# A change to a kernel

A Trainium2 kernel in Tile. Each change is traced through the code before it is run; then its result is given, and at the end why.

## The kernel

This version passes the check below. Parts that the changes do not touch are left out, as marked.

~~~python
import math
from contextlib import ExitStack
import numpy as np
import concourse.bass as bass
import concourse.tile as tile
from concourse import mybir
from concourse.masks import make_identity
from concourse._compat import with_exitstack
F32 = mybir.dt.float32
U32 = mybir.dt.uint32
I32 = mybir.dt.int32
AF = mybir.ActivationFunctionType
ALU = mybir.AluOpType
AX = mybir.AxisListType
P = 128
B, S, D = 4, 512, 128
H, DH = 8, 16
NT = S // P
NG = 2
E0, F0 = 8, 512
E1, F1 = 14, 256
INNER = 256
GROUPS = ((0, 1), (2, 3))
GT = len(GROUPS[0]) * NT
NOV = GT - 1
_COLS = {}
def _col_layout():
    at = 0
    for name, n in (
        ("ln_gamma", 1), ("ln_beta", 1), ("bq", 1), ("u", 1), ("v", 1), ("bk", NG), ("rms_w", 1),
        ("b_in", 4), ("conv_w", 6), ("conv_b", 2), ("ba", 2), ("bb", 2), ("bc", 2),
        ("gamma", 1), ("beta", 1), ("b1_0", E0 * F0 // P), ("b1_1", E1 * F1 // P),
        ("gate", E0), ("router", E1),
    ):
        _COLS[name] = (at, n)
        at += n
    return at
NCOLS = _col_layout()
W_BDQT, W_RHS, W_BDK, W_BDV, W_WO = 0, 1, 7, 9, 10
NW = 12
R_BO0, R_BV, R_BO1 = 0, 1, 2
T_LA, T_LB, T_RA, T_RB, T_PE = 0, 1, 2, 3, 4
@with_exitstack
def tile_kernel(ctx: ExitStack, tc: tile.TileContext, x, wpack, cols, rows, tabs, b2bd0, b2bd1,
                W1_0, W2_0, W_in, Wabc, Wo1, W1_1, W2_1, out):
    nc = tc.nc
    const = ctx.enter_context(tc.tile_pool(name="const", bufs=1))
    keep = ctx.enter_context(tc.tile_pool(name="keep", bufs=B))
    keep2 = ctx.enter_context(tc.tile_pool(name="keep2", bufs=2))
    small = ctx.enter_context(tc.tile_pool(name="small", bufs=3))
    psum = ctx.enter_context(tc.tile_pool(name="psum", bufs=2, space=bass.MemoryType.PSUM))
    attn_ctx = ExitStack()
    ap1 = attn_ctx.enter_context(tc.tile_pool(name="ap1", bufs=1))
    ap2 = attn_ctx.enter_context(tc.tile_pool(name="ap2", bufs=2))
    ap3 = attn_ctx.enter_context(tc.tile_pool(name="ap3", bufs=3))
    def ps(tag, name):
        return psum.tile([P, 512], F32, tag=tag, name=name)
    xs = [keep.tile([P, NT, D], F32, tag="xs", name=f"xs{b}") for b in range(B)]
    def load_x(b):
        nc.sync.dma_start(xs[b], x[b].rearrange("(n p) d -> p n d", p=P))
    load_x(0)
    colt = const.tile([P, NCOLS], F32, name="colt")
    nc.sync.dma_start(colt, cols)
    wp = ap1.tile([P, NW, P], F32, name="wp")
    nc.sync.dma_start(wp, wpack.rearrange("p (n d) -> p n d", d=P))
    tab = ap1.tile([P, NG, 5, S], F32, name="tab")
    for g in range(NG):
        nc.sync.dma_start(tab[:, g], tabs[g])
    rowt = const.tile([P, 3, D], F32, name="rowt")
# ... lines 70 to 72 left out
    b2t0 = const.tile([P, NT * D], F32, name="b2t0")
    nc.sync.dma_start(b2t0, b2bd0)
    w1t0 = const.tile([P, E0, F0], F32, name="w1t0")
    w2t0 = const.tile([P, E0, F0 // P, D], F32, name="w2t0")
# ... lines 77 to 79 left out
    wint = const.tile([P, 2 * INNER], F32, name="wint")
    nc.sync.dma_start(wint, W_in)
    wabct = const.tile([P, 3, 2, INNER], F32, name="wabct")
    for i, w in enumerate(Wabc):
        nc.sync.dma_start(wabct[:, i], w.rearrange("(c p) f -> p c f", p=P))
    wo1t = const.tile([P, 2, D], F32, name="wo1t")
    nc.sync.dma_start(wo1t, Wo1.rearrange("(c p) d -> p c d", p=P))
    def col(name, i=0):
        at = _COLS[name][0] + i
        return colt[:, at : at + 1]
    def colr(name):
        at, n = _COLS[name]
        return colt[:, at : at + n]
    ident = const.tile([P, P], F32, name="ident")
    make_identity(nc, ident)
    eps5 = const.tile([P, 1], F32, name="eps5")
    nc.gpsimd.memset(eps5, 1e-5)
    eps6 = const.tile([P, 1], F32, name="eps6")
    nc.gpsimd.memset(eps6, 1e-6)
    low = const.tile([P, P], F32, name="low")
    nc.gpsimd.memset(low, 1.0)
    nc.gpsimd.affine_select(out=low, in_=low, compare_op=ALU.is_ge, fill=0.0, base=0,
                            pattern=[[-1, P]], channel_multiplier=1)
    nxt = const.tile([P, P + 1], F32, name="nxt")
    nc.gpsimd.memset(nxt, 0.0)
    nc.gpsimd.affine_select(out=nxt, in_=nxt, compare_op=ALU.not_equal, fill=1.0, base=1,
                            pattern=[[-1, P + 1]], channel_multiplier=1)
    tri = const.tile([P, P], F32, name="tri")
    nc.gpsimd.memset(tri, 1.0)
    nc.gpsimd.affine_select(out=tri, in_=tri, compare_op=ALU.is_ge, fill=0.0, base=0,
                            pattern=[[1, P]], channel_multiplier=-1)
    ones = const.tile([P, P], F32, name="ones")
    nc.gpsimd.memset(ones, 1.0)
    def counting(name, pattern, base=0, channel_multiplier=0):
        shape = [P, *(n for _, n in pattern)]
        whole = const.tile(shape, I32, name=f"{name}i")
        nc.gpsimd.iota(whole, pattern=pattern, base=base, channel_multiplier=channel_multiplier)
        t = const.tile(shape, F32, name=name)
        nc.gpsimd.tensor_copy(t, whole)
        return t
    row = counting("row", [[0, 1]], channel_multiplier=1)
# ... lines 121 to 129 left out
    zero = const.tile([P, 3, D], F32, name="zero")
# ... lines 131 to 137 left out
    def rsqrt_of(src, n, eps, scale, name):
        root = small.tile([P, n], F32, tag=f"root{n}", name=f"root_{name}")
        nc.scalar.activation(root, src, AF.Sqrt, bias=eps, scale=scale)
        rstd = small.tile([P, n], F32, tag=f"rstd{n}", name=f"rstd_{name}")
        nc.vector.reciprocal(rstd, root)
        return rstd
    def normalize(dst, src, name):
        st = small.tile([P, NT, 6], F32, tag="st", name=f"st_{name}")
        mv = small.tile([P, NT, 2], F32, tag="mv", name=f"mv_{name}")
        for n in range(NT):
            nc.vector.bn_stats(st[:, n, :], src[:, n, :])
        for n in range(NT):
            nc.vector.bn_aggr(mv[:, n, :], st[:, n, :])
        rstd = rsqrt_of(mv[:, :, 1], NT, eps5, 1.0, name)
        for n in range(NT):
            nc.vector.tensor_scalar(dst[:, n, :], src[:, n, :], mv[:, n, 0:1], rstd[:, n : n + 1],
                                    ALU.subtract, ALU.mult)
    def transposed(src, tag, name):
        pt = ps(tag, name)
        for n in range(NT):
            nc.tensor.transpose(pt[:, n * P : (n + 1) * P], src[:, n, :], ident)
        return pt
    def over(ap, n_e):
        return ap.unsqueeze(2).to_broadcast([P, NT, n_e])
    chosen, shares, slots, extra = {}, {}, {}, {}
    def route(xT, weights, n_e, b2t, base, b, layer):
        nm = f"{layer}_{b}"
        gr, at = b // len(GROUPS[0]), b % len(GROUPS[0]) * NT
        if at == 0:
            chosen[layer, gr] = keep2.tile([P, GT, n_e], F32, tag=f"chosen{layer}", name=f"chosen{nm}")
        mine = chosen[layer, gr][:, at : at + NT, :]
        pl = ps("p3", f"pl{nm}")
        lg = pl[:, : NT * n_e].rearrange("p (n e) -> p n e", e=n_e)
        for n in range(NT):
            nc.tensor.matmul(lg[:, n, :], lhsT=xT[:, n * P : (n + 1) * P], rhs=weights, start=True, stop=True)
        mx = small.tile([P, NT], F32, tag="mx", name=f"mx{nm}")
        nc.vector.tensor_reduce(mx, lg, AX.X, ALU.max)
        eq = small.tile([P, NT, n_e], F32, tag=f"eq{n_e}", name=f"eq{nm}")
        nc.vector.tensor_tensor(eq, lg, over(mx, n_e), ALU.is_equal)
        ex = small.tile([P, NT, n_e], F32, tag=f"ex{n_e}", name=f"ex{nm}")
# ... lines 178 to 180 left out
        first = small.tile([P, NT], F32, tag="first", name=f"first{nm}")
        nc.vector.tensor_reduce(first, eq, AX.X, ALU.max)
        nc.vector.tensor_tensor(mine, eq, over(first, n_e), ALU.is_equal)
        sm = small.tile([P, NT], F32, tag="sm", name=f"sm{nm}")
        nc.vector.tensor_reduce(sm, ex, AX.X, ALU.add)
        share = keep.tile([P, NT], F32, tag=f"share{layer}", name=f"share{nm}")
        nc.vector.reciprocal(share, sm)
        shares[layer, b] = share
        w = small.tile([P, NT, 32], F32, tag="w", name=f"w{nm}")
        nc.gpsimd.memset(w, 0.0)
        nc.vector.tensor_tensor(w[:, :, :n_e], mine, over(share, n_e), ALU.mult)
        pw = ps("p3", f"pw{nm}")
        nc.tensor.transpose(pw[:, :P], w.rearrange("p n e -> p (n e)"), ident)
        wT = small.tile([P, P], F32, tag="wT", name=f"wT{nm}")
        nc.scalar.copy(wT, pw[:, :P])
        pb = ps("p3", f"pb{nm}")
        nc.tensor.matmul(pb, lhsT=wT, rhs=b2t, start=True, stop=True)
        return base, pb
    def add_b2(base, pb):
        flat = base.rearrange("p n d -> p (n d)")
        nc.vector.tensor_tensor(flat, pb, flat, ALU.add)
    def dispatch(gr, rows_of, n_e, n_f, b1, layer):
        nm = f"{layer}_{gr}"
        nf = n_f // P
        eq = chosen[layer, gr]
        cum = small.tile([P, GT + 1, n_e], F32, tag=f"cum{layer}", name=f"cum{nm}")
# ... lines 207 to 209 left out
        pc = ps("p3", f"cnt{nm}")
        nc.tensor.matmul(pc[:, :n_e], lhsT=ones, rhs=cum[:, GT, :], start=True, stop=True)
        pr_ = ps("p3", f"rank{nm}")
        flat = pr_[:, : GT * n_e]
        nc.tensor.matmul(flat, lhsT=tri, rhs=eq.rearrange("p n e -> p (n e)"), start=True, stop=False)
        nc.tensor.matmul(flat, lhsT=ones, rhs=cum[:, :GT, :].rearrange("p n e -> p (n e)"), start=False, stop=True)
        rank = flat.rearrange("p (n e) -> p n e", e=n_e)
        more = small.tile([P, n_e, NOV], F32, tag=f"more{layer}", name=f"more{nm}")
        nc.vector.tensor_tensor(more, pc[:, :n_e].unsqueeze(2).to_broadcast([P, n_e, NOV]), over_[n_e], ALU.is_gt)
        nb = small.tile([P, n_e], F32, tag=f"nb{layer}", name=f"nb{nm}")
        nc.vector.tensor_reduce(nb, more, AX.X, ALU.add)
        end = small.tile([P, n_e], F32, tag=f"end{layer}", name=f"end{nm}")
        nc.vector.tensor_tensor_scan(end, ones[:, :n_e], nb, 0.0, ALU.mult, ALU.add)
        begin = small.tile([P, n_e], F32, tag=f"begin{layer}", name=f"begin{nm}")
        nc.vector.tensor_tensor(begin, end, nb, ALU.subtract)
        jump = small.tile([P, n_e], F32, tag=f"jump{layer}", name=f"jump{nm}")
        nc.vector.scalar_tensor_tensor(jump, begin, float(P), slot1[n_e], ALU.mult, ALU.add)
        far = small.tile([P, GT, n_e], F32, tag=f"far{layer}", name=f"far{nm}")
# ... lines 228 to 232 left out
        slot = small.tile([P, GT], F32, tag="slot", name=f"slot{nm}")
        nc.vector.tensor_reduce(slot, far, AX.X, ALU.add)
        at = keep2.tile([P, GT], I32, tag=f"at{layer}", name=f"at{nm}")
# ... lines 236 to 246 left out
        past = small.tile([P, NOV, n_e], F32, tag=f"past{layer}", name=f"past{nm}")
        nc.vector.tensor_tensor(past, end.unsqueeze(1).to_broadcast([P, NOV, n_e]), block[n_e], ALU.is_le)
        who = small.tile([P, NOV], F32, tag="who", name=f"who{nm}")
        nc.vector.tensor_reduce(who, past, AX.X, ALU.add)
        nc.vector.tensor_scalar(who, who, float(n_e - 1), None, ALU.min)
        idx = keep2.tile([P, 1 + nf, NOV], I32, tag=f"idx{layer}", name=f"idx{nm}")
        nc.vector.tensor_scalar(idx[:, 0, :], who, float(P), row, ALU.mult, ALU.add)
        whole = small.tile([P, NOV], F32, tag="whole", name=f"whole{nm}")
# ... lines 255 to 258 left out
        pick = small.tile([P, NOV, n_e], F32, tag=f"past{layer}", name=f"pick{nm}")
        nc.vector.tensor_tensor(pick, ramps[n_e].unsqueeze(1).to_broadcast([P, NOV, n_e]),
                                who.unsqueeze(2).to_broadcast([P, NOV, n_e]), ALU.is_equal)
        b1x = keep2.tile([P, NOV, nf], F32, tag=f"b1x{layer}", name=f"b1x{nm}")
        all_b1 = colr(b1).rearrange("p (e c) -> p c e", c=nf)
        for c in range(nf):
            one_b1 = small.tile([P, NOV, n_e], F32, tag=f"oneb1_{layer}", name=f"oneb1_{nm}_{c}")
# ... lines 266 to 268 left out
    wq = ap1.tile([P, NG, 4, P], F32, name="wq")
    qb = ap1.tile([P, NG, 2], F32, name="qb")
    bqu = ap1.tile([P, 1], F32, name="bqu")
    bqv = ap1.tile([P, 1], F32, name="bqv")
    nc.vector.tensor_tensor(bqu, col("bq"), col("u"), ALU.add)
    nc.vector.tensor_tensor(bqv, col("bq"), col("v"), ALU.add)
    for g in range(NG):
        pw = ps("p0", f"pwq{g}")
        nc.tensor.matmul(pw[:, : 3 * P], lhsT=wp[:, W_BDQT, :],
                         rhs=wp[:, W_RHS + 3 * g : W_RHS + 3 * g + 3, :].rearrange("p n d -> p (n d)"),
                         start=True, stop=True)
        nc.vector.tensor_copy(wq[:, g, 0:3, :].rearrange("p n d -> p (n d)"), pw[:, : 3 * P])
        nc.vector.tensor_tensor(wq[:, g, 3, :], wq[:, g, 0, :], wq[:, g, 1, :], ALU.add)
        pb = ps("p1", f"pqb{g}")
        nc.tensor.matmul(pb[:, 0:1], lhsT=wp[:, W_RHS + 3 * g, :], rhs=bqu, start=True, stop=False)
        nc.tensor.matmul(pb[:, 0:1], lhsT=wp[:, W_RHS + 3 * g + 1, :], rhs=bqv, start=False, stop=True)
        nc.tensor.matmul(pb[:, 1:2], lhsT=wp[:, W_RHS + 3 * g + 2, :], rhs=bqv, start=True, stop=True)
        nc.vector.tensor_copy(qb[:, g, :], pb[:, 0:2])
    def attn_prep(b):
        xh = ap2.tile([P, NT, D], F32, tag="xh", name=f"xh{b}")
        normalize(xh, xs[b], f"a{b}")
        yield
        xnT = ap2.tile([P, S + 1], F32, tag="xnT", name=f"xnT{b}")
        nc.gpsimd.memset(xnT[:, S : S + 1], 0.0)
        pt = transposed(xh, "p3", f"pxn{b}")
        nc.scalar.activation(xnT[:, :S], pt, AF.Identity, bias=col("ln_beta"), scale=col("ln_gamma"))
        xb = ap2.tile([P, NT, D], F32, tag="xb", name=f"xb{b}")
        for n in range(NT):
            nc.gpsimd.tensor_tensor(xb[:, n, :], xs[b][:, n, :], rowt[:, R_BO0, :], ALU.add)
        QL = ap2.tile([P, NG, S], F32, tag="QL", name=f"QL{b}")
        QR = ap2.tile([P, NG, S], F32, tag="QR", name=f"QR{b}")
        K = ap2.tile([P, NG, S], F32, tag="K", name=f"K{b}")
        V = ap2.tile([P, NT, H, 2 * DH], F32, tag="V", name=f"V{b}")
        nc.gpsimd.memset(V, 0.0)
        yield
        for g in range(NG):
            for side, dst in ((0, QL), (1, QR)):
                nm = f"{b}_{g}_{side}"
                pa = ps("p3", f"pqa{nm}")
                if side == 0:
                    nc.tensor.matmul(pa, lhsT=wq[:, g, 3, :], rhs=xnT[:, 0:S], start=True, stop=True)
                else:
                    nc.tensor.matmul(pa, lhsT=wq[:, g, 0, :], rhs=xnT[:, 0:S], start=True, stop=False)
                    nc.tensor.matmul(pa, lhsT=wq[:, g, 1, :], rhs=xnT[:, 1 : S + 1], start=False, stop=True)
                t1 = ap2.tile([P, S], F32, tag="t1", name=f"t1{nm}")
                nc.vector.scalar_tensor_tensor(t1, pa, qb[:, g, 0:1], tab[:, g, T_LA + 2 * side, :], ALU.add, ALU.mult)
                pb = ps("p3", f"pqb{nm}")
                nc.tensor.matmul(pb, lhsT=wq[:, g, 2, :], rhs=xnT[:, side : S + side], start=True, stop=True)
                t2 = ap2.tile([P, S], F32, tag="t2", name=f"t2{nm}")
                nc.vector.scalar_tensor_tensor(t2, pb, qb[:, g, 1:2], tab[:, g, T_LB + 2 * side, :], ALU.add, ALU.mult)
                nc.gpsimd.tensor_tensor(dst[:, g, :], t1, t2, ALU.add)
                yield
            pk = ps("p3", f"pk{b}_{g}")
            nc.tensor.matmul(pk, lhsT=wp[:, W_BDK + g, :], rhs=xnT[:, 0:S], start=True, stop=True)
            nc.vector.scalar_tensor_tensor(K[:, g, :], pk, col("bk", g), tab[:, g, T_PE, :], ALU.add, ALU.add)
            yield
        pv = ps("p3", f"pv{b}")
        for n in range(NT):
            nc.tensor.matmul(pv[:, n * P : (n + 1) * P], lhsT=xnT[:, n * P : (n + 1) * P], rhs=wp[:, W_BDV, :],
                             start=True, stop=True)
        for n in range(NT):
            nc.vector.tensor_tensor(V[:, n, :, :DH], pv[:, n * P : (n + 1) * P].rearrange("p (h d) -> p h d", d=DH),
                                    rowt[:, R_BV, :].rearrange("p (h d) -> p h d", d=DH), ALU.add)
        prepared[b] = (QL, QR, K, V, xb)
    prepared = {}
    x1, xf_of, xfT = {}, {}, {}
    def scores(b, t, h):
        QL, QR, K, _, _ = prepared[b]
        g, j = h // 4, 32 * (h % 4)
        rows_ = slice(j, j + 32)
        q = slice(t * P, (t + 1) * P)
        nm = f"{b}_{t}_{h}"
        c0 = t * P
        main = ps("p0", f"main{nm}")
        aux = ps("p1", f"aux{nm}")
        wd = min(P + 1, S - c0)
        if t > 0:
            nc.tensor.matmul(main[:, :c0], lhsT=QL[rows_, g, q], rhs=K[rows_, g, :c0], start=True, stop=True)
        nc.tensor.matmul(main[:, c0:], lhsT=QR[rows_, g, q], rhs=K[rows_, g, c0:], start=True, stop=True)
        nc.tensor.matmul(aux[:, :P], lhsT=QL[rows_, g, q], rhs=K[rows_, g, c0 : c0 + P], start=True, stop=True)
        nc.tensor.matmul(aux[:, P : P + wd], lhsT=QL[j : j + DH, g, q], rhs=K[j : j + DH, g, c0 : c0 + wd],
                         start=True, stop=True)
        nc.vector.copy_predicated(main[:, c0 : c0 + P], low.bitcast(U32), aux[:, :P])
        nc.vector.copy_predicated(main[:, c0 : c0 + wd], nxt[:, :wd].bitcast(U32), aux[:, P : P + wd])
        nmax = small.tile([P, 1], F32, tag="nmax", name=f"nmax{nm}")
        nc.vector.tensor_reduce(nmax, main, AX.X, ALU.max, negate=True)
        pr = ap3.tile([P, S], F32, tag="pr", name=f"pr{nm}")
        sm = small.tile([P, 1], F32, tag="rowsum", name=f"rowsum{nm}")
        nc.scalar.activation(pr, main, AF.Exp, bias=nmax, accum_out=sm)
        rinv = small.tile([P, 1], F32, tag="rinv", name=f"rinv{nm}")
        nc.vector.reciprocal(rinv, sm)
        pn = ap3.tile([P, S], F32, tag="pn", name=f"pn{nm}")
        nc.gpsimd.tensor_scalar(pn, pr, rinv, 1.0, ALU.mult, ALU.mult)
        return pn
    def flip(b, t, h, pn):
        nm = f"{b}_{t}_{h}"
        ptr = ps("p2", f"ptr{nm}")
        for c in range(NT):
            nc.tensor.transpose(ptr[:, c * P : (c + 1) * P], pn[:, c * P : (c + 1) * P], ident)
        prT = ap3.tile([P, NT, P], F32, tag="prT", name=f"prT{nm}")
        nc.scalar.copy(prT.rearrange("p c q -> p (c q)"), ptr)
        return prT
    ctxs, xrs = {}, {}
    def values(b, t, h, prT):
        V = prepared[b][3]
        if h == 0:
            ctxs[b, t] = ps("p3", f"ctx{b}_{t}")
        g, j = h // 4, 32 * (h % 4)
        for c in range(NT):
            nc.tensor.matmul(ctxs[b, t][j : j + 32, g * P : (g + 1) * P], lhsT=V[:, c, h, :], rhs=prT[:, c, :],
                             start=(c == 0), stop=(c == NT - 1))
        if h == H - 1:
            project(b, t)
    def project(b, t):
        nm = f"{b}_{t}"
        xb = prepared[b][4]
        cT = ap2.tile([P, NG, P], F32, tag="cT", name=f"cT{nm}")
        nc.scalar.copy(cT.rearrange("p g q -> p (g q)"), ctxs[b, t][:, : NG * P])
        po = ps("p3", f"po{nm}")
        for g in range(NG):
            nc.tensor.matmul(po[:, :D], lhsT=cT[:, g, :], rhs=wp[:, W_WO + g, :], start=(g == 0), stop=(g == NG - 1))
        if t == 0:
            xrs[b] = ap2.tile([P, NT, D], F32, tag="xr", name=f"xr{b}")
        nc.vector.tensor_tensor(xrs[b][:, t, :], po[:, :D], xb[:, t, :], ALU.add)
    def attn_end(b):
        x1[b] = keep.tile([P, NT, D], F32, tag="x1", name=f"x1_{b}")
        normalize(x1[b], xrs[b], f"b{b}")
        ms = small.tile([P, NT], F32, tag="ms", name=f"ms{b}")
        sq = ap2.tile([P, D], F32, tag="sq", name=f"sq{b}")
        for n in range(NT):
            nc.scalar.activation(sq, x1[b][:, n, :], AF.Square, accum_out=ms[:, n : n + 1])
        rr = rsqrt_of(ms, NT, eps6, 1.0 / D, f"r{b}")
        xf = keep2.tile([P, NT, D], F32, tag="xf", name=f"xf{b}")
        xf_of[b] = xf
        for n in range(NT):
            nc.vector.tensor_scalar(xf[:, n, :], x1[b][:, n, :], rr[:, n : n + 1], None, ALU.mult)
        yield
        pt = transposed(xf, "p3", f"pxf{b}")
        xfT[b] = keep2.tile([P, S], F32, tag="xfT", name=f"xfT{b}")
        nc.scalar.activation(xfT[b], pt, AF.Identity, scale=col("rms_w"))
        yield
        after = route(xfT[b], colr("gate"), E0, b2t0, x1[b], b, 0)
        yield
        if b == GROUPS[b // len(GROUPS[0])][-1]:
            dispatch(b // len(GROUPS[0]), xf_of, E0, F0, "b1_0", 0)
        add_b2(*after)
    def drain(gen):
        for _ in gen:
            pass
    drain(attn_prep(0))
    steps = [(b, t, h) for b in range(B) for t in range(NT) for h in range(H)]
    side = []
    probs, flipped = {}, {}
    for k in range(len(steps) + 3):
        if k < len(steps):
            b, t, h = steps[k]
            if t == 1 and h == 0:
                if b > 0:
                    side.append(attn_end(b - 1))
                if b + 1 < B:
                    side.append(attn_prep(b + 1))
            probs[k] = scores(b, t, h)
        if 0 <= k - 2 < len(steps):
            flipped[k - 2] = flip(*steps[k - 2], probs.pop(k - 2))
        if k >= 3:
            values(*steps[k - 3], flipped.pop(k - 3))
        if side and next(side[0], "end") == "end":
            side.pop(0)
    for gen in side:
        drain(gen)
    drain(attn_end(B - 1))
    attn_ctx.close()
    mid = ctx.enter_context(tc.tile_pool(name="mid", bufs=2))
    one = ctx.enter_context(tc.tile_pool(name="one", bufs=1))
    dyn = ctx.enter_context(tc.tile_pool(name="dyn", bufs=3))
    late = ctx.enter_context(tc.tile_pool(name="late", bufs=B))
    b2t1 = one.tile([P, NT * D], F32, name="b2t1")
    nc.sync.dma_start(b2t1, b2bd1)
    w1t1 = one.tile([P, E1, F1], F32, name="w1t1")
    w2t1 = one.tile([P, E1, F1 // P, D], F32, name="w2t1")
# ... lines 449 to 451 left out
    x2, x3, x3T, res = {}, {}, {}, {}
    def experts(gr, layer, w1t, w2t, W1, W2, n_e, n_f, b1, func, scale):
        nf = n_f // P
        nblocks = n_e + NOV
        nm = f"{layer}_{gr}"
# ... lines 457 to 459 left out
        def take(i):
            wd = dyn.tile([P, 2 * n_f], F32, tag="wd", name=f"wd{nm}_{i}")
            parts = [(wd[:, :n_f], W1r, 0, n_e * P)]
            parts += [(wd[:, n_f + c * D : n_f + (c + 1) * D], W2r, 1 + c, n_e * n_f) for c in range(nf)]
            for to, of, k, n in parts:
                nc.gpsimd.indirect_dma_start(
                    out=to, out_offset=None, in_=of,
                    in_offset=bass.IndirectOffsetOnAxis(ap=idx[:, k, i : i + 1], axis=0),
                    bounds_check=n - 1, oob_is_err=False)
            extras[i] = wd
        def w1_of(j, fc):
            at = slice(fc * P, (fc + 1) * P)
            return w1t[:, j, at] if j < n_e else extras[j - n_e][:, at]
        def w2_of(j, fc):
            return w2t[:, j, fc, :] if j < n_e else extras[j - n_e][:, n_f + fc * D : n_f + (fc + 1) * D]
        sets = [range(k, min(k + 4, nblocks)) for k in range(0, nblocks, 4)]
        xts, ys, hs = {}, {}, {}
        def fetch(s):
            js = sets[s]
            rows_ = mid.tile([P, 4, D], F32, tag="rows", name=f"rows{nm}_{s}")
            nc.sync.dma_start(rows_[:, : len(js), :],
                              sent[layer, gr][js[0] * P : (js[-1] + 1) * P].rearrange("(n p) d -> p n d", p=P))
            pt = ps("p3", f"pxs{nm}_{s}")
            for n in range(len(js)):
                nc.tensor.transpose(pt[:, n * P : (n + 1) * P], rows_[:, n, :], ident)
            xt = mid.tile([P, 4 * P], F32, tag="xt", name=f"xt{nm}_{s}")
            if scale is None:
# ... lines 487 to 490 left out
        def up(j):
            xt = xts[j // 4]
            ph = ps(("p0", "p1")[j % 2], f"ph{nm}_{j}")
            for fc in range(nf):
                nc.tensor.matmul(ph[:, fc * P : (fc + 1) * P], lhsT=w1_of(j, fc),
                                 rhs=xt[:, j % 4 * P : (j % 4 + 1) * P], start=True, stop=True)
            hb = mid.tile([P, nf, P], F32, tag="hb", name=f"hb{nm}_{j}")
            bias = colr(b1)[:, j * nf : (j + 1) * nf] if j < n_e else b1x[:, j - n_e, :]
            nc.vector.tensor_tensor(hb, ph[:, : nf * P].rearrange("p (c t) -> p c t", t=P),
                                    bias.unsqueeze(2).to_broadcast([P, nf, P]), ALU.add)
            nc.scalar.activation(hb, hb, func)
            hs[j] = hb
        def down(j):
            hT = hs.pop(j)
            py = ps("p2", f"py{nm}_{j}")
            for fc in range(nf):
                nc.tensor.matmul(py[:, :D], lhsT=hT[:, fc, :], rhs=w2_of(j, fc), start=(fc == 0), stop=(fc == nf - 1))
            if j % 4 == 0:
                ys[j // 4] = mid.tile([P, 4, D], F32, tag="ys", name=f"ys{nm}_{j}")
            y = ys[j // 4]
            nc.vector.tensor_copy(y[:, j % 4, :], py[:, :D])
            js = sets[j // 4]
            if j == js[-1]:
                nc.sync.dma_start(made[layer, gr][js[0] * P : (j + 1) * P].rearrange("(n p) d -> p n d", p=P),
                                  y[:, : len(js), :])
# ... lines 516 to 527 left out
    def collect(b, layer, base):
        gr, at = b // len(GROUPS[0]), b % len(GROUPS[0]) * NT
        back = mid.tile([P, NT, D], F32, tag="back", name=f"back{layer}_{b}")
        for n in range(NT):
            nc.gpsimd.indirect_dma_start(
                out=back[:, n, :], out_offset=None, in_=made[layer, gr][:, :],
                in_offset=bass.IndirectOffsetOnAxis(ap=slots[layer, gr][:, at + n : at + n + 1], axis=0),
                bounds_check=n_slots[layer] * P - 1, oob_is_err=False)
        for n in range(NT):
            nc.vector.scalar_tensor_tensor(base[:, n, :], back[:, n, :], shares[layer, b][:, n : n + 1],
                                           base[:, n, :], ALU.mult, ALU.add)
    def recurrence(b):
        xh = mid.tile([P, NT, D], F32, tag="gxh", name=f"gxh{b}")
        normalize(xh, x2[b], f"g{b}")
        xb = mid.tile([P, NT, D], F32, tag="gxb", name=f"gxb{b}")
        nc.vector.scalar_tensor_tensor(xb, x2[b], 2.0, rowt[:, R_BO1, :].unsqueeze(1).to_broadcast([P, NT, D]),
                                       ALU.mult, ALU.add)
        yield
        pt = transposed(xh, "p3", f"pgx{b}")
        xnT = mid.tile([P, S], F32, tag="gxnT", name=f"gxnT{b}")
        nc.vector.tensor_scalar(xnT, pt, col("gamma"), col("beta"), ALU.mult, ALU.add)
        yield
        pp = one.tile([P, 2, S + 2], F32, tag="pp", name=f"pp{b}")
        cv = one.tile([P, 2, S], F32, tag="cv", name=f"cv{b}")
        sg = one.tile([P, 2, S], F32, tag="sg", name=f"sg{b}")
        u = one.tile([P, 2, S], F32, tag="u", name=f"u{b}")
        for i in range(2):
            nc.gpsimd.memset(pp[:, i, 0:2], 0.0)
            pj = ps("p3", f"pj{b}_{i}")
            nc.tensor.matmul(pj, lhsT=wint[:, i * P : (i + 1) * P], rhs=xnT, start=True, stop=True)
            nc.vector.tensor_scalar(pp[:, i, 2:], pj, col("b_in", i), None, ALU.add)
            nc.vector.tensor_scalar(cv[:, i, :], pp[:, i, 2:], col("conv_w", 3 * i + 2), col("conv_b", i),
                                    ALU.mult, ALU.add)
            for k in (1, 0):
                nc.vector.scalar_tensor_tensor(cv[:, i, :], pp[:, i, k : k + S], col("conv_w", 3 * i + k),
                                               cv[:, i, :], ALU.mult, ALU.add)
        yield
        for i in range(2):
            pj = ps("p3", f"pg{b}_{i}")
            nc.tensor.matmul(pj, lhsT=wint[:, (2 + i) * P : (3 + i) * P], rhs=xnT, start=True, stop=True)
            nc.scalar.activation(sg[:, i, :], pj, AF.Sigmoid, bias=col("b_in", 2 + i))
            nc.scalar.activation(u[:, i, :], cv[:, i, :], AF.Sigmoid)
            nc.vector.tensor_tensor(u[:, i, :], u[:, i, :], cv[:, i, :], ALU.mult)
# ... lines 571 to 573 left out
        for k, (name, func) in enumerate((("ba", AF.Sigmoid), ("bb", AF.Sigmoid), ("bc", AF.Tanh))):
            gt = one.tile([P, 2, S], F32, tag=f"gt{k}", name=f"gt{k}_{b}")
            for i in range(2):
                pa = ps("p3", f"pa{k}_{b}_{i}")
                for kc in range(2):
                    nc.tensor.matmul(pa, lhsT=wabct[:, k, kc, i * P : (i + 1) * P], rhs=u[:, kc, :],
                                     start=(kc == 0), stop=(kc == 1))
                nc.scalar.activation(gt[:, i, :], pa, func, bias=col(name, i))
            gates.append(gt)
        ga, gb, gc = gates
        for i in range(2):
            nc.vector.tensor_tensor(gb[:, i, :], gb[:, i, :], u[:, i, :], ALU.mult)
            nc.vector.tensor_tensor_scan(cv[:, i, :], ga[:, i, :], gb[:, i, :], 0.0, ALU.mult, ALU.add)
            nc.vector.tensor_tensor(gc[:, i, :], gc[:, i, :], cv[:, i, :], ALU.mult)
            nc.vector.tensor_tensor(gc[:, i, :], gc[:, i, :], u[:, i, :], ALU.add)
        yield
        po = ps("p3", f"pgo{b}")
        for n in range(NT):
            for kc in range(2):
                nc.tensor.matmul(po[:, n * P : (n + 1) * P], lhsT=gc[:, kc, n * P : (n + 1) * P], rhs=wo1t[:, kc, :],
                                 start=(kc == 0), stop=(kc == 1))
        flat = xb.rearrange("p n d -> p (n d)")
        nc.vector.tensor_tensor(flat, po, flat, ALU.add)
        x3[b] = keep.tile([P, NT, D], F32, tag="x1", name=f"x3_{b}")
        normalize(x3[b], xb, f"h{b}")
        yield
        pt = transposed(x3[b], "p3", f"px3{b}")
        x3T[b] = keep2.tile([P, S], F32, tag="xfT", name=f"x3T{b}")
        nc.vector.tensor_copy(x3T[b], pt)
        yield
        after = route(x3T[b], colr("router"), E1, b2t1, res[b], b, 1)
# ... lines 605 to 608 left out
    def layer0_end(b):
        collect(b, 0, x1[b])
        x2[b] = keep.tile([P, NT, D], F32, tag="xs", name=f"x2_{b}")
        normalize(x2[b], x1[b], f"c{b}")
    def layer1_end(b):
        collect(b, 1, res[b])
        normalize(res[b], res[b], f"d{b}")
        nc.sync.dma_start(out[b].rearrange("(n p) d -> p n d", p=P), res[b])
    for gr in range(len(GROUPS)):
        experts(gr, 0, w1t0, w2t0, W1_0, W2_0, E0, F0, "b1_0", AF.Silu, col("rms_w"))
    for gr, batches in enumerate(GROUPS):
        for b in batches:
            layer0_end(b)
        for b in batches:
            res[b] = late.tile([P, NT, D], F32, tag="res", name=f"res{b}")
# ... lines 624 to 652 left out
def _lay_out(i):
# ... lines 654 to 658 left out
    def put(name, a):
        at, n = _COLS[name]
        cols[:, at : at + n] = np.asarray(a).reshape(n, P).T
# ... lines 662 to 676 left out
    put("bq", np.tile(i["L0_attn_bq"], H))
# ... lines 678 to 690 left out
    rows = np.stack([i["L0_attn_bo"], np.tile(i["L0_attn_bv"], H), i["L1_attn_bo"]]).reshape(1, 3 * D)
    def by_tile(b2):
        o = np.zeros((NT, 32, NT, D), f4)
        for n in range(NT):
            o[n, : b2.shape[0], n] = b2
        return o.reshape(P, NT * D)
# ... lines 697 to 704 left out
def kernel(**inputs):
# ... lines 706 to 710 left out
    for name, v in _lay_out(inputs).items():
        v = np.ascontiguousarray(v)
        arrays[f"in_{name}_dram"] = v
        a[name] = nc.dram_tensor(f"in_{name}_dram", v.shape, mybir.dt.from_np(v.dtype), kind="ExternalInput").ap()
    o = nc.dram_tensor("out_0_dram", (B, S, D), F32, kind="ExternalOutput").ap()
# ... lines 716 to 722 left out
~~~

## The check

Each version is built for the chip and then run in the instruction-level simulator with its race detector on. The run must end, and the outputs must be finite and agree with the reference within bounds. A version can fail by a data race, a semaphore race, a deadlock, NaN or inf, wrong values, a read of memory that it has not written, or a refusal by the build. The simulator fills memory that was never written with NaN and refuses most reads of bytes that still belong to an earlier tile. Tile gives a tile its slot at its first write; tiles of one tag take their slots in the order in which the code first writes them, while other ready work may be reordered; a deadlock over slots is found when the kernel is built.

## Change 1, to the kernel above

~~~diff
--- before.py
+++ after.py
@@ -50,11 +50,12 @@
     small = ctx.enter_context(tc.tile_pool(name="small", bufs=3))
     psum = ctx.enter_context(tc.tile_pool(name="psum", bufs=2, space=bass.MemoryType.PSUM))
     attn_ctx = ExitStack()
+    psum_a = attn_ctx.enter_context(tc.tile_pool(name="psum_a", bufs=1, space=bass.MemoryType.PSUM))
     ap1 = attn_ctx.enter_context(tc.tile_pool(name="ap1", bufs=1))
     ap2 = attn_ctx.enter_context(tc.tile_pool(name="ap2", bufs=2))
-    ap3 = attn_ctx.enter_context(tc.tile_pool(name="ap3", bufs=3))
-    def ps(tag, name):
-        return psum.tile([P, 512], F32, tag=tag, name=name)
+    ap6 = attn_ctx.enter_context(tc.tile_pool(name="ap6", bufs=6))
+    def ps(name):
+        return psum.tile([P, 512], F32, tag="any", name=name)
     xs = [keep.tile([P, NT, D], F32, tag="xs", name=f"xs{b}") for b in range(B)]
     def load_x(b):
         nc.sync.dma_start(xs[b], x[b].rearrange("(n p) d -> p n d", p=P))
@@ -100,10 +101,10 @@
     nc.gpsimd.memset(low, 1.0)
     nc.gpsimd.affine_select(out=low, in_=low, compare_op=ALU.is_ge, fill=0.0, base=0,
                             pattern=[[-1, P]], channel_multiplier=1)
-    nxt = const.tile([P, P + 1], F32, name="nxt")
-    nc.gpsimd.memset(nxt, 0.0)
-    nc.gpsimd.affine_select(out=nxt, in_=nxt, compare_op=ALU.not_equal, fill=1.0, base=1,
-                            pattern=[[-1, P + 1]], channel_multiplier=1)
+    spread = const.tile([P, P], F32, name="spread")
+    nc.gpsimd.memset(spread, 0.0)
+    nc.gpsimd.affine_select(out=spread, in_=spread, compare_op=ALU.not_equal, fill=1.0, base=-DH,
+                            pattern=[[-2 * DH, 4], [0, 2 * DH]], channel_multiplier=1)
     tri = const.tile([P, P], F32, name="tri")
     nc.gpsimd.memset(tri, 1.0)
     nc.gpsimd.affine_select(out=tri, in_=tri, compare_op=ALU.is_ge, fill=0.0, base=0,
@@ -152,8 +153,8 @@
         for n in range(NT):
             nc.vector.tensor_scalar(dst[:, n, :], src[:, n, :], mv[:, n, 0:1], rstd[:, n : n + 1],
                                     ALU.subtract, ALU.mult)
-    def transposed(src, tag, name):
-        pt = ps(tag, name)
+    def transposed(src, name):
+        pt = ps(name)
         for n in range(NT):
             nc.tensor.transpose(pt[:, n * P : (n + 1) * P], src[:, n, :], ident)
         return pt
@@ -166,7 +167,7 @@
         if at == 0:
             chosen[layer, gr] = keep2.tile([P, GT, n_e], F32, tag=f"chosen{layer}", name=f"chosen{nm}")
         mine = chosen[layer, gr][:, at : at + NT, :]
-        pl = ps("p3", f"pl{nm}")
+        pl = ps(f"pl{nm}")
         lg = pl[:, : NT * n_e].rearrange("p (n e) -> p n e", e=n_e)
         for n in range(NT):
             nc.tensor.matmul(lg[:, n, :], lhsT=xT[:, n * P : (n + 1) * P], rhs=weights, start=True, stop=True)
@@ -189,11 +190,11 @@
         w = small.tile([P, NT, 32], F32, tag="w", name=f"w{nm}")
         nc.gpsimd.memset(w, 0.0)
         nc.vector.tensor_tensor(w[:, :, :n_e], mine, over(share, n_e), ALU.mult)
-        pw = ps("p3", f"pw{nm}")
+        pw = ps(f"pw{nm}")
         nc.tensor.transpose(pw[:, :P], w.rearrange("p n e -> p (n e)"), ident)
         wT = small.tile([P, P], F32, tag="wT", name=f"wT{nm}")
         nc.scalar.copy(wT, pw[:, :P])
-        pb = ps("p3", f"pb{nm}")
+        pb = ps(f"pb{nm}")
         nc.tensor.matmul(pb, lhsT=wT, rhs=b2t, start=True, stop=True)
         return base, pb
     def add_b2(base, pb):
@@ -207,9 +208,9 @@
         nc.vector.memset(cum[:, 0, :], 0.0)
         for n in range(GT):
             nc.vector.tensor_tensor(cum[:, n + 1, :], cum[:, n, :], eq[:, n, :], ALU.add)
-        pc = ps("p3", f"cnt{nm}")
+        pc = ps(f"cnt{nm}")
         nc.tensor.matmul(pc[:, :n_e], lhsT=ones, rhs=cum[:, GT, :], start=True, stop=True)
-        pr_ = ps("p3", f"rank{nm}")
+        pr_ = ps(f"rank{nm}")
         flat = pr_[:, : GT * n_e]
         nc.tensor.matmul(flat, lhsT=tri, rhs=eq.rearrange("p n e -> p (n e)"), start=True, stop=False)
         nc.tensor.matmul(flat, lhsT=ones, rhs=cum[:, :GT, :].rearrange("p n e -> p (n e)"), start=False, stop=True)
@@ -273,13 +274,13 @@
     nc.vector.tensor_tensor(bqu, col("bq"), col("u"), ALU.add)
     nc.vector.tensor_tensor(bqv, col("bq"), col("v"), ALU.add)
     for g in range(NG):
-        pw = ps("p0", f"pwq{g}")
+        pw = ps(f"pwq{g}")
         nc.tensor.matmul(pw[:, : 3 * P], lhsT=wp[:, W_BDQT, :],
                          rhs=wp[:, W_RHS + 3 * g : W_RHS + 3 * g + 3, :].rearrange("p n d -> p (n d)"),
                          start=True, stop=True)
         nc.vector.tensor_copy(wq[:, g, 0:3, :].rearrange("p n d -> p (n d)"), pw[:, : 3 * P])
         nc.vector.tensor_tensor(wq[:, g, 3, :], wq[:, g, 0, :], wq[:, g, 1, :], ALU.add)
-        pb = ps("p1", f"pqb{g}")
+        pb = ps(f"pqb{g}")
         nc.tensor.matmul(pb[:, 0:1], lhsT=wp[:, W_RHS + 3 * g, :], rhs=bqu, start=True, stop=False)
         nc.tensor.matmul(pb[:, 0:1], lhsT=wp[:, W_RHS + 3 * g + 1, :], rhs=bqv, start=False, stop=True)
         nc.tensor.matmul(pb[:, 1:2], lhsT=wp[:, W_RHS + 3 * g + 2, :], rhs=bqv, start=True, stop=True)
@@ -290,7 +291,7 @@
         yield
         xnT = ap2.tile([P, S + 1], F32, tag="xnT", name=f"xnT{b}")
         nc.gpsimd.memset(xnT[:, S : S + 1], 0.0)
-        pt = transposed(xh, "p3", f"pxn{b}")
+        pt = transposed(xh, f"pxn{b}")
         nc.scalar.activation(xnT[:, :S], pt, AF.Identity, bias=col("ln_beta"), scale=col("ln_gamma"))
         xb = ap2.tile([P, NT, D], F32, tag="xb", name=f"xb{b}")
         for n in range(NT):
@@ -299,30 +300,30 @@
         QR = ap2.tile([P, NG, S], F32, tag="QR", name=f"QR{b}")
         K = ap2.tile([P, NG, S], F32, tag="K", name=f"K{b}")
         V = ap2.tile([P, NT, H, 2 * DH], F32, tag="V", name=f"V{b}")
-        nc.gpsimd.memset(V, 0.0)
+        nc.gpsimd.memset(V[:, :, :, DH:], 0.0)
+        nc.gpsimd.memset(V[:, :, :, DH : DH + 1], 1.0)
         yield
         for g in range(NG):
             for side, dst in ((0, QL), (1, QR)):
                 nm = f"{b}_{g}_{side}"
-                pa = ps("p3", f"pqa{nm}")
+                pa = ps(f"pqa{nm}")
                 if side == 0:
                     nc.tensor.matmul(pa, lhsT=wq[:, g, 3, :], rhs=xnT[:, 0:S], start=True, stop=True)
                 else:
                     nc.tensor.matmul(pa, lhsT=wq[:, g, 0, :], rhs=xnT[:, 0:S], start=True, stop=False)
                     nc.tensor.matmul(pa, lhsT=wq[:, g, 1, :], rhs=xnT[:, 1 : S + 1], start=False, stop=True)
-                t1 = ap2.tile([P, S], F32, tag="t1", name=f"t1{nm}")
-                nc.vector.scalar_tensor_tensor(t1, pa, qb[:, g, 0:1], tab[:, g, T_LA + 2 * side, :], ALU.add, ALU.mult)
-                pb = ps("p3", f"pqb{nm}")
+                nc.vector.scalar_tensor_tensor(dst[:, g, :], pa, qb[:, g, 0:1], tab[:, g, T_LA + 2 * side, :], ALU.add, ALU.mult)
+                pb = ps(f"pqb{nm}")
                 nc.tensor.matmul(pb, lhsT=wq[:, g, 2, :], rhs=xnT[:, side : S + side], start=True, stop=True)
                 t2 = ap2.tile([P, S], F32, tag="t2", name=f"t2{nm}")
                 nc.vector.scalar_tensor_tensor(t2, pb, qb[:, g, 1:2], tab[:, g, T_LB + 2 * side, :], ALU.add, ALU.mult)
-                nc.gpsimd.tensor_tensor(dst[:, g, :], t1, t2, ALU.add)
+                nc.gpsimd.tensor_tensor(dst[:, g, :], dst[:, g, :], t2, ALU.add)
                 yield
-            pk = ps("p3", f"pk{b}_{g}")
+            pk = ps(f"pk{b}_{g}")
             nc.tensor.matmul(pk, lhsT=wp[:, W_BDK + g, :], rhs=xnT[:, 0:S], start=True, stop=True)
             nc.vector.scalar_tensor_tensor(K[:, g, :], pk, col("bk", g), tab[:, g, T_PE, :], ALU.add, ALU.add)
             yield
-        pv = ps("p3", f"pv{b}")
+        pv = ps(f"pv{b}")
         for n in range(NT):
             nc.tensor.matmul(pv[:, n * P : (n + 1) * P], lhsT=xnT[:, n * P : (n + 1) * P], rhs=wp[:, W_BDV, :],
                              start=True, stop=True)
@@ -332,61 +333,74 @@
         prepared[b] = (QL, QR, K, V, xb)
     prepared = {}
     x1, xf_of, xfT = {}, {}, {}
-    def scores(b, t, h):
+    def scores(b, t, p, between):
         QL, QR, K, _, _ = prepared[b]
-        g, j = h // 4, 32 * (h % 4)
-        rows_ = slice(j, j + 32)
+        nm = f"{b}_{t}_{p}"
         q = slice(t * P, (t + 1) * P)
+        c0 = t * P
+        wd = min(P, S - c0 - 1)
+        main = psum_a.tile([P, 2, S], F32, tag="main", bufs=2, name=f"main{nm}")
+        aux = psum_a.tile([P, 2, 2, P], F32, tag="aux", name=f"aux{nm}")
+        def score(i, out, Q, k0, k1, n=2 * DH):
+            h = 2 * p + i
+            r = slice(32 * (h % 4), 32 * (h % 4) + n)
+            nc.tensor.matmul(out, lhsT=Q[r, h // 4, q], rhs=K[r, h // 4, k0:k1], start=True, stop=True)
+        def diagonal(i):
+            score(i, aux[:, i, 0, :], QL, c0, c0 + P)
+            score(i, aux[:, i, 1, :wd], QL, c0 + 1, c0 + 1 + wd, DH)
+        diagonal(0)
+        score(1, main[:, 1, c0:], QR, c0, S)
+        if t > 0:
+            score(0, main[:, 0, :c0], QL, 0, c0)
+            score(1, main[:, 1, :c0], QL, 0, c0)
+        between()
+        score(0, main[:, 0, c0:], QR, c0, S)
+        diagonal(1)
+        nc.vector.copy_predicated(main[:, :, c0 : c0 + P], low.bitcast(U32).unsqueeze(1).to_broadcast([P, 2, P]),
+                                  aux[:, :, 0, :])
+        nc.vector.copy_predicated(main[:, :, c0 + 1 : c0 + 1 + wd],
+                                  ident[:, :wd].bitcast(U32).unsqueeze(1).to_broadcast([P, 2, wd]), aux[:, :, 1, :wd])
+        nmax = small.tile([P, 2], F32, tag="nmax", name=f"nmax{nm}")
+        nc.vector.tensor_reduce(nmax, main, AX.X, ALU.max, negate=True)
+        prs = []
+        for i in range(2):
+            pr = ap6.tile([P, S], F32, tag="pr", name=f"pr{nm}_{i}")
+            nc.scalar.activation(pr, main[:, i, :], AF.Exp, bias=nmax[:, i : i + 1])
+            prs.append(pr)
+        return prs
+    def flip(b, t, h, pr):
         nm = f"{b}_{t}_{h}"
-        c0 = t * P
-        main = ps("p0", f"main{nm}")
-        aux = ps("p1", f"aux{nm}")
-        wd = min(P + 1, S - c0)
-        if t > 0:
-            nc.tensor.matmul(main[:, :c0], lhsT=QL[rows_, g, q], rhs=K[rows_, g, :c0], start=True, stop=True)
-        nc.tensor.matmul(main[:, c0:], lhsT=QR[rows_, g, q], rhs=K[rows_, g, c0:], start=True, stop=True)
-        nc.tensor.matmul(aux[:, :P], lhsT=QL[rows_, g, q], rhs=K[rows_, g, c0 : c0 + P], start=True, stop=True)
-        nc.tensor.matmul(aux[:, P : P + wd], lhsT=QL[j : j + DH, g, q], rhs=K[j : j + DH, g, c0 : c0 + wd],
-                         start=True, stop=True)
-        nc.vector.copy_predicated(main[:, c0 : c0 + P], low.bitcast(U32), aux[:, :P])
-        nc.vector.copy_predicated(main[:, c0 : c0 + wd], nxt[:, :wd].bitcast(U32), aux[:, P : P + wd])
-        nmax = small.tile([P, 1], F32, tag="nmax", name=f"nmax{nm}")
-        nc.vector.tensor_reduce(nmax, main, AX.X, ALU.max, negate=True)
-        pr = ap3.tile([P, S], F32, tag="pr", name=f"pr{nm}")
-        sm = small.tile([P, 1], F32, tag="rowsum", name=f"rowsum{nm}")
-        nc.scalar.activation(pr, main, AF.Exp, bias=nmax, accum_out=sm)
-        rinv = small.tile([P, 1], F32, tag="rinv", name=f"rinv{nm}")
-        nc.vector.reciprocal(rinv, sm)
-        pn = ap3.tile([P, S], F32, tag="pn", name=f"pn{nm}")
-        nc.gpsimd.tensor_scalar(pn, pr, rinv, 1.0, ALU.mult, ALU.mult)
-        return pn
-    def flip(b, t, h, pn):
-        nm = f"{b}_{t}_{h}"
-        ptr = ps("p2", f"ptr{nm}")
+        ptr = psum_a.tile([P, S], F32, tag="ptr", name=f"ptr{nm}")
         for c in range(NT):
-            nc.tensor.transpose(ptr[:, c * P : (c + 1) * P], pn[:, c * P : (c + 1) * P], ident)
-        prT = ap3.tile([P, NT, P], F32, tag="prT", name=f"prT{nm}")
+            nc.tensor.transpose(ptr[:, c * P : (c + 1) * P], pr[:, c * P : (c + 1) * P], ident)
+        prT = ap6.tile([P, NT, P], F32, tag="prT", name=f"prT{nm}")
         nc.scalar.copy(prT.rearrange("p c q -> p (c q)"), ptr)
         return prT
-    ctxs, xrs = {}, {}
-    def values(b, t, h, prT):
+    cTs, xrs = {}, {}
+    def values(b, t, g, prTs):
         V = prepared[b][3]
-        if h == 0:
-            ctxs[b, t] = ps("p3", f"ctx{b}_{t}")
-        g, j = h // 4, 32 * (h % 4)
+        nm = f"{b}_{t}_{g}"
+        pc = ps(f"ctx{nm}")
         for c in range(NT):
-            nc.tensor.matmul(ctxs[b, t][j : j + 32, g * P : (g + 1) * P], lhsT=V[:, c, h, :], rhs=prT[:, c, :],
-                             start=(c == 0), stop=(c == NT - 1))
-        if h == H - 1:
-            project(b, t)
+            for i in range(4):
+                nc.tensor.matmul(pc[32 * i : 32 * i + 32, :P], lhsT=V[:, c, 4 * g + i, :], rhs=prTs[i][:, c, :],
+                                 start=(c == 0), stop=(c == NT - 1))
+        if g == 0:
+            cTs[b, t] = ap2.tile([P, NG, P], F32, tag="cT", name=f"cT{b}_{t}")
+        nc.vector.tensor_copy(cTs[b, t][:, g, :], pc[:, :P])
     def project(b, t):
         nm = f"{b}_{t}"
         xb = prepared[b][4]
-        cT = ap2.tile([P, NG, P], F32, tag="cT", name=f"cT{nm}")
-        nc.scalar.copy(cT.rearrange("p g q -> p (g q)"), ctxs[b, t][:, : NG * P])
-        po = ps("p3", f"po{nm}")
+        cT = cTs.pop((b, t)).rearrange("p g q -> p (g q)")
+        pn = ps(f"pn{nm}")
+        nc.tensor.matmul(pn[:, : NG * P], lhsT=spread, rhs=cT, start=True, stop=True)
+        cN = ap2.tile([P, NG * P], F32, tag="cN", name=f"cN{nm}")
+        nc.vector.reciprocal(cN, pn[:, : NG * P])
+        nc.vector.tensor_tensor(cN, cN, cT, ALU.mult)
+        po = ps(f"po{nm}")
         for g in range(NG):
-            nc.tensor.matmul(po[:, :D], lhsT=cT[:, g, :], rhs=wp[:, W_WO + g, :], start=(g == 0), stop=(g == NG - 1))
+            nc.tensor.matmul(po[:, :D], lhsT=cN[:, g * P : (g + 1) * P], rhs=wp[:, W_WO + g, :],
+                             start=(g == 0), stop=(g == NG - 1))
         if t == 0:
             xrs[b] = ap2.tile([P, NT, D], F32, tag="xr", name=f"xr{b}")
         nc.vector.tensor_tensor(xrs[b][:, t, :], po[:, :D], xb[:, t, :], ALU.add)
@@ -403,7 +417,7 @@
         for n in range(NT):
             nc.vector.tensor_scalar(xf[:, n, :], x1[b][:, n, :], rr[:, n : n + 1], None, ALU.mult)
         yield
-        pt = transposed(xf, "p3", f"pxf{b}")
+        pt = transposed(xf, f"pxf{b}")
         xfT[b] = keep2.tile([P, S], F32, tag="xfT", name=f"xfT{b}")
         nc.scalar.activation(xfT[b], pt, AF.Identity, scale=col("rms_w"))
         yield
@@ -416,29 +430,41 @@
         for _ in gen:
             pass
     drain(attn_prep(0))
-    steps = [(b, t, h) for b in range(B) for t in range(NT) for h in range(H)]
+    steps = [(b, t, p) for b in range(B) for t in range(NT) for p in range(H // 2)]
     side = []
     probs, flipped = {}, {}
-    for k in range(len(steps) + 3):
+    for k in range(len(steps) + 2):
+        def turn(i):
+            if k >= 2:
+                b, t, p = steps[k - 2]
+                flipped[2 * p + i] = flip(b, t, 2 * p + i, probs[k - 2][i])
+        turn(0)
         if k < len(steps):
-            b, t, h = steps[k]
-            if t == 1 and h == 0:
+            b, t, p = steps[k]
+            if t == 1 and p == 0:
                 if b > 0:
                     side.append(attn_end(b - 1))
                 if b + 1 < B:
                     side.append(attn_prep(b + 1))
-            probs[k] = scores(b, t, h)
-        if 0 <= k - 2 < len(steps):
-            flipped[k - 2] = flip(*steps[k - 2], probs.pop(k - 2))
-        if k >= 3:
-            values(*steps[k - 3], flipped.pop(k - 3))
-        if side and next(side[0], "end") == "end":
-            side.pop(0)
+            probs[k] = scores(b, t, p, lambda: turn(1))
+        else:
+            turn(1)
+        if k >= 2:
+            del probs[k - 2]
+            b, t, p = steps[k - 2]
+            if p % 2 == 1:
+                values(b, t, p // 2, [flipped.pop(4 * (p // 2) + i) for i in range(4)])
+            if p == H // 2 - 1:
+                project(b, t)
+        for _ in range(2):
+            if side and next(side[0], "end") == "end":
+                side.pop(0)
     for gen in side:
         drain(gen)
     drain(attn_end(B - 1))
     attn_ctx.close()
     mid = ctx.enter_context(tc.tile_pool(name="mid", bufs=2))
+    psum_e = ctx.enter_context(tc.tile_pool(name="psum_e", bufs=3, space=bass.MemoryType.PSUM))
     one = ctx.enter_context(tc.tile_pool(name="one", bufs=1))
     dyn = ctx.enter_context(tc.tile_pool(name="dyn", bufs=3))
     late = ctx.enter_context(tc.tile_pool(name="late", bufs=B))
@@ -479,7 +505,7 @@
             rows_ = mid.tile([P, 4, D], F32, tag="rows", name=f"rows{nm}_{s}")
             nc.sync.dma_start(rows_[:, : len(js), :],
                               sent[layer, gr][js[0] * P : (js[-1] + 1) * P].rearrange("(n p) d -> p n d", p=P))
-            pt = ps("p3", f"pxs{nm}_{s}")
+            pt = ps(f"pxs{nm}_{s}")
             for n in range(len(js)):
                 nc.tensor.transpose(pt[:, n * P : (n + 1) * P], rows_[:, n, :], ident)
             xt = mid.tile([P, 4 * P], F32, tag="xt", name=f"xt{nm}_{s}")
@@ -490,7 +516,7 @@
             xts[s] = xt
         def up(j):
             xt = xts[j // 4]
-            ph = ps(("p0", "p1")[j % 2], f"ph{nm}_{j}")
+            ph = psum_e.tile([P, 512], F32, tag="ph", name=f"ph{nm}_{j}")
             for fc in range(nf):
                 nc.tensor.matmul(ph[:, fc * P : (fc + 1) * P], lhsT=w1_of(j, fc),
                                  rhs=xt[:, j % 4 * P : (j % 4 + 1) * P], start=True, stop=True)
@@ -502,7 +528,7 @@
             hs[j] = hb
         def down(j):
             hT = hs.pop(j)
-            py = ps("p2", f"py{nm}_{j}")
+            py = psum_e.tile([P, 512], F32, tag="py", name=f"py{nm}_{j}")
             for fc in range(nf):
                 nc.tensor.matmul(py[:, :D], lhsT=hT[:, fc, :], rhs=w2_of(j, fc), start=(fc == 0), stop=(fc == nf - 1))
             if j % 4 == 0:
@@ -543,7 +569,7 @@
         nc.vector.scalar_tensor_tensor(xb, x2[b], 2.0, rowt[:, R_BO1, :].unsqueeze(1).to_broadcast([P, NT, D]),
                                        ALU.mult, ALU.add)
         yield
-        pt = transposed(xh, "p3", f"pgx{b}")
+        pt = transposed(xh, f"pgx{b}")
         xnT = mid.tile([P, S], F32, tag="gxnT", name=f"gxnT{b}")
         nc.vector.tensor_scalar(xnT, pt, col("gamma"), col("beta"), ALU.mult, ALU.add)
         yield
@@ -553,7 +579,7 @@
         u = one.tile([P, 2, S], F32, tag="u", name=f"u{b}")
         for i in range(2):
             nc.gpsimd.memset(pp[:, i, 0:2], 0.0)
-            pj = ps("p3", f"pj{b}_{i}")
+            pj = ps(f"pj{b}_{i}")
             nc.tensor.matmul(pj, lhsT=wint[:, i * P : (i + 1) * P], rhs=xnT, start=True, stop=True)
             nc.vector.tensor_scalar(pp[:, i, 2:], pj, col("b_in", i), None, ALU.add)
             nc.vector.tensor_scalar(cv[:, i, :], pp[:, i, 2:], col("conv_w", 3 * i + 2), col("conv_b", i),
@@ -563,7 +589,7 @@
                                                cv[:, i, :], ALU.mult, ALU.add)
         yield
         for i in range(2):
-            pj = ps("p3", f"pg{b}_{i}")
+            pj = ps(f"pg{b}_{i}")
             nc.tensor.matmul(pj, lhsT=wint[:, (2 + i) * P : (3 + i) * P], rhs=xnT, start=True, stop=True)
             nc.scalar.activation(sg[:, i, :], pj, AF.Sigmoid, bias=col("b_in", 2 + i))
             nc.scalar.activation(u[:, i, :], cv[:, i, :], AF.Sigmoid)
@@ -574,7 +600,7 @@
         for k, (name, func) in enumerate((("ba", AF.Sigmoid), ("bb", AF.Sigmoid), ("bc", AF.Tanh))):
             gt = one.tile([P, 2, S], F32, tag=f"gt{k}", name=f"gt{k}_{b}")
             for i in range(2):
-                pa = ps("p3", f"pa{k}_{b}_{i}")
+                pa = ps(f"pa{k}_{b}_{i}")
                 for kc in range(2):
                     nc.tensor.matmul(pa, lhsT=wabct[:, k, kc, i * P : (i + 1) * P], rhs=u[:, kc, :],
                                      start=(kc == 0), stop=(kc == 1))
@@ -587,7 +613,7 @@
             nc.vector.tensor_tensor(gc[:, i, :], gc[:, i, :], cv[:, i, :], ALU.mult)
             nc.vector.tensor_tensor(gc[:, i, :], gc[:, i, :], u[:, i, :], ALU.add)
         yield
-        po = ps("p3", f"pgo{b}")
+        po = ps(f"pgo{b}")
         for n in range(NT):
             for kc in range(2):
                 nc.tensor.matmul(po[:, n * P : (n + 1) * P], lhsT=gc[:, kc, n * P : (n + 1) * P], rhs=wo1t[:, kc, :],
@@ -597,7 +623,7 @@
         x3[b] = keep.tile([P, NT, D], F32, tag="x1", name=f"x3_{b}")
         normalize(x3[b], xb, f"h{b}")
         yield
-        pt = transposed(x3[b], "p3", f"px3{b}")
+        pt = transposed(x3[b], f"px3{b}")
         x3T[b] = keep2.tile([P, S], F32, tag="xfT", name=f"x3T{b}")
         nc.vector.tensor_copy(x3T[b], pt)
         yield
~~~

### Trace

1. The hunks, in order.
 - Pools: `psum_a` (bufs=1) is added, `ap3` becomes `ap6` (bufs=6), and `ps(name)` uses the single tag "any".
 - `nxt` becomes `spread` [128,128].
 - `transposed`, `route`, `dispatch`, the wq setup and the recurrence: only the tag changes.
 - `attn_prep`: V is partly zeroed and gets a ones column; `t1` is replaced by `dst`.
 - `scores`: two heads per call, with `main` [P,2,512], `aux` [P,2,2,128] and a callback.
 - `flip` reads the unnormalized `pr`. `values` works per four heads. `project` normalizes through `spread`.
 - The driver has 64 steps at lag 2, with two side turns per step. `psum_e` holds `ph` and `py` with bufs=3.

2. PSUM banks. In attention, `any` takes 2. `main` is 2×512×4 = 4096 B, which is 2 banks times 2 slots = 4. `aux` is 2048 B = 1, and `ptr` is 1. The sum is 8 of 8. After `attn_ctx.close()`, `any` takes 2, `ph` 3 and `py` 3: again 8. Each `score` output stays inside `main[:, i, ...]` or `aux[:, i, ...]`, so no matmul crosses a bank.

3. SBUF. The attention pools change by pr+prT 12×2048 − (pr+pn+prT) 9×2048 = +6144, t1 −4096 and cN +2048: net +4096, less 192 for `rowsum` and `rinv`. In bytes, with 32 B padding:
 - ap1: 6144+20480+4096+96 = 30816.
 - ap2: xh 4096, xnT 4160, xb 4096, QL/QR/K 24576, V 8192, t2 4096, cT 2048, cN 2048, xr 4096, sq 1024 = 58432.
 - ap6: 24576.
 - Together 113824.

 The later phase, which already fits, has `one` 59424, `mid` 32768, `dyn` 12288 and `late` 8192 = 112672 from its printed lines. The peak of these pools therefore grows by about 1.2 KB. For the common pools, the printed part is const near 50.2 KB plus about 3 KB of counting tables, keep 16640, keep2 10624 and small about 18 KB, or roughly 98.4 KB. The total is near 212.2 KB against about 208 KiB. Left-out lines of `dispatch` may hold more small tags, so the total cannot be closed. It is tight, and no printed line exceeds the limit.

4. Does the mask change keep the same elements? `nxt` was one at j = p+1, applied from column c0. Now `ident[:, :wd]` is applied from c0+1, where `aux[:, i, 1, j]` holds key c0+1+j; at j = p that is key c0+p+1. For t=3, wd = min(128, 127) = 127, ending at column 512. For t=0, wd=128 covers columns 1..128. `low` covers j ≤ p, which is disjoint from j = p+1. These are the same elements. `aux[:, 1, 127]` at t=3 is unwritten and unread.

5. Is `main` written in full? `c0:` comes from QR for both heads, and `:c0` from QL when t>0. Both are present before `copy_predicated`. The predicated copy has one PSUM data input and an SBUF mask, as the Vector engine allows.

6. Two row tiles in one bank: `aux` takes `diagonal(0)` from rows 32(h%4) and `diagonal(1)` from the next 32 rows. The Trainium skill's PSUM page says concurrent writes from different row tiles into one bank collide, and Tile gives only queue order here. Steps k≥2 put full-height transposes between them in code. At k=0 and 1 `between()` is empty, and a transpose waiting for `ptr` could be passed by ready work. For k=0 the order is diag(0) on A (128+128 columns), score(1) 512 columns on B, score(0) 512 columns on A, then diag(1) on B. The TensorE page states that matmuls start and complete in program order. `diagonal(1)` also queues on B behind 512 columns of head 1 at every t (t=3: 128+384), against at most 256 of diag(0). Thus `score(1, main[:, 1, c0:], QR, c0, S)` separates them even without transposes. `main[:, i]` is only written by head i's row tile, so each bank sees one.

7. `aux` across steps: the next `diagonal(0)` needs the slot, which the two `copy_predicated` calls release. `copy_predicated` needs only this step's matmuls. No cycle.

8. `pr` lifetime: 2 per step, and steps k, k−1, k−2 are live = 6. `pr(k,0)` takes the slot of `pr(k−3,0)`, whose flip was at step k−1. `prT`: heads 0..3 are flipped over two steps, then `values` reads them; the sixth tile after head 0 is written after that read in code. Both fit.

9. Can the "any" tag deadlock with two slots? `pb` of `route` lives until `add_b2`, written after `dispatch`, whose `cnt` and `rank` need slots. `cnt` is released by `more` and `nb`'s source chain, which does not need `rank`: `more` reads `pc` and a constant. So `rank` gets that slot with `pb` still held. `add_b2` also needs only `pb` and x1. In `project`, `pn` is read by the reciprocal before `po` is first written. `values` drains `pc` at once, where the old context tile was held for eight heads. Pressure has dropped.

10. `values`: four groups are open in one bank, at partitions 32i with M=32. The PSUM page clears bits per bank and per 32-partition quadrant, so c==0 of group i touches only its own quadrant. All 128 partitions of `[:, :P]` are written before `tensor_copy`.

11. Normalization. V: `DH:` is zeroed, then column 16 is set to one, both on GpSimd, an overlap that Tile orders; `:DH` is written by the four adds before `prepared[b]`. Row 32a+16 of the context is therefore the sum of exp, at least 1. `spread` is one where p = 16+32a for m in 32a..32a+31, so `pn[m]` is that head's sum. The reciprocal is finite. Row 32a+16 of cN becomes 1 rather than 0 and meets the matching row of `wp[:, W_WO+g]`. Its packing is in `_lay_out`, left out. The padded layout leaves no head value for that row, but the printed lines cannot prove it is zero.

12. `affine_select` on `spread` has a two-level pattern 4×32 over a flat 128-wide operand. The counts agree at 128; whether rank is also checked, the Trainium skill does not say.

13. Driver: from t=1, 12 steps × 2 = 24 turns serve `attn_end` (4) and `attn_prep` (9), so `prepared[b+1]` exists in time. `attn_end(b−1)` is appended at k=16b+4, after `project(b−1,3)` at 16b+1. At the tail, k=64 and 65, `turn(1)` runs in the else branch, and the last `values` and `project` follow. `turn` has its own b, t, p and runs inside the same trip.

14. In-place `dst = dst + t2` on GpSimd: SBUF operands with equal addresses, written first by the Vector op. Tracked by Tile.

15. Weighing: no printed line yields a certain fault. The open points are the SBUF margin and the unseen rows of Wo. The riskiest new access is `diagonal(1)` into the bank of `diagonal(0)`, closed by `score(1, main[:, 1, c0:], QR, c0, S)` ahead of it on the same row tile. The forecast is that the check will be met.

Verdict before the run: it passes the check (chance of passing: 69 in 100).

### Result

The version failed with a data race.

~~~text
PsumBankConflict: PSUM bank conflict (core 0): PE WRITE(aux0_0_0_333) and the earlier PE WRITE(aux0_0_0_333) both use PSUM bank 6, partitions 0-31, and nothing orders them: the earlier instruction is PE instruction #25 and engine PE is only synchronized with PE instructions through #24. PSUM collision: two Tensor Engine matmuls from different row tiles (stationary operands at SBUF partitions 0 and 32, tiling mode 32x128) write the same PSUM bank quadrant (partitions 0-127 and 0-127) without ordering. The PE array runs different row tiles of one tiling mode concurrently; on trn2 this is NRT error 1004 (PSUM_COLLISION) at 4 or more fp32 columns per matmul and silently wrong sums at 1-2 columns.
Prior Instruction I-335 :  PE Matmult out=[dt.float32@aux0_0_0_333_set+128:[[512, 128], [1, 128]]] in=[dt.float32@K0_279_set+1:[[1024, 16], [1, 128]], dt.float32@QL0_277_set:[[1024, 16], [1, 128]]] start_tensor_calc=True stop_tensor_calc=True tile_size=(32, 128) tile_position=(0, 0)  update:S[PE_49]++1
Current Instruction I-338 :  PE Matmult out=[dt.float32@aux0_0_0_333_set+256:[[512, 128], [1, 128]]] in=[dt.float32@K0_279_set+32768:[[1024, 32], [1, 128]], dt.float32@QL0_277_set+32768:[[1024, 32], [1, 128]]] start_tensor_calc=True stop_tensor_calc=True tile_size=(32, 128) tile_position=(32, 0) 
~~~

## Why change 1 failed

Another version passed the same check. Against the failing version:

~~~diff
--- before.py
+++ after.py
@@ -340,7 +340,7 @@
         c0 = t * P
         wd = min(P, S - c0 - 1)
         main = psum_a.tile([P, 2, S], F32, tag="main", bufs=2, name=f"main{nm}")
-        aux = psum_a.tile([P, 2, 2, P], F32, tag="aux", name=f"aux{nm}")
+        aux = psum_a.tile([P, 2, 4, P], F32, tag="aux", name=f"aux{nm}")
         def score(i, out, Q, k0, k1, n=2 * DH):
             h = 2 * p + i
             r = slice(32 * (h % 4), 32 * (h % 4) + n)
@@ -370,7 +370,7 @@
         return prs
     def flip(b, t, h, pr):
         nm = f"{b}_{t}_{h}"
-        ptr = psum_a.tile([P, S], F32, tag="ptr", name=f"ptr{nm}")
+        ptr = ps(f"ptr{nm}")
         for c in range(NT):
             nc.tensor.transpose(ptr[:, c * P : (c + 1) * P], pr[:, c * P : (c + 1) * P], ident)
         prT = ap6.tile([P, NT, P], F32, tag="prT", name=f"prT{nm}")
~~~

The message pairs two PE writes into `aux0_0_0`. I-335 writes elements +128 from K and QL at SBUF partition 0 with 16 rows, which is the second matmul of `diagonal(0)`. I-338 writes +256 from partition 32 with 32 rows, which is the first matmul of `diagonal(1)`. The tile `[P, 2, 2, P]` holds 2×2×128×4 = 2048 B per partition, one bank, so heads 0 and 1 write one bank from row tiles (0, 0) and (32, 0).

The two instructions share only PE's queue order. The language rule is that Tile gives two TensorE instructions queue order only, which does not suffice across row tiles. The PSUM page leaves that synchronization to software. The message confirms it: PE is synchronized only through #24, and I-335 is #25.

The repair's `[P, 2, 4, P]` takes 4096 B, so `aux[:, i]` is a bank per head, half of it unused. `ptr = ps(f"ptr{nm}")` frees the bank that pays for it: 2 + 4 + 2 = 8. This cures the sharing.

The PSUM page and the message give error 1004 for real overlap at this width. Whether this pair overlaps on a chip is unclear and not run: 512-column matmuls are issued between them, one on each row tile.

The trace in hindsight. Step 6 went wrong. It named the exact pair and the rule, noted that Tile gives "only queue order here", and then closed the hazard with `score(1, main[:, 1, c0:], QR, c0, S)` ahead on the same row tile. That turned a likely timing separation into an ordering. In-order starts and completions of matmuls were taken to be enough, although the PSUM page requires synchronization for just this pair.

The printed code decided it: `aux` fills one bank, `r = slice(32 * (h % 4), 32 * (h % 4) + n)` gives the two heads different row tiles, and no other engine's result lies between the two `diagonal` calls at k=0, where `turn` does nothing.

Step 15 repeated the error by ranking this access as closed. The old kernel had the same kind of `aux` matmuls, but its tile was per head, so only one row tile wrote each bank between waits. Step 6's remark on `main` holds: each of its banks sees one row tile.

To carry over. When heads are merged into one PSUM tile, compute each matmul's bank and its stationary operand's start partition. Two row tiles of one tiling mode that write the same bank quadrant need a real wait or an explicit drain between them, since PE queue order, even with a long matmul in between, did not satisfy the check.
